# A change to a kernel

A Trainium2 kernel in raw Bass. Each change is traced through the code before it is run; then its result is given, and at the end why.

## The inputs

From the reference program:

~~~python
kernel_name = 'mk_gnn_preln_d2_gnn_r8_1c6ff8'
~~~

The reference program's inputs, by name, type and shape:

~~~text
x: float32 [1250, 512]
src: int32 [41250]
dst: int32 [41250]
edge_attr_128: float32 [41250, 128]
edge_attr_20: float32 [41250, 20]
edge_attr_4: float32 [41250, 4]
edge_weight: float32 [41250]
L0_gnn_W1: float32 [512, 640]
L0_gnn_b1: float32 [512]
L0_gnn_W2: float32 [512, 512]
L0_gnn_b2: float32 [512]
L0_gnn_W_ih: float32 [1536, 512]
L0_gnn_W_hh: float32 [1536, 512]
L0_gnn_b_ih: float32 [1536]
L0_gnn_b_hh: float32 [1536]
L0_gnn_gamma: float32 [512]
L0_gnn_beta: float32 [512]
L0_gnn_run_mean: float32 [512]
L0_gnn_run_var: float32 [512]
L1_gnn_w_in2f_s: float32 [128, 32]
L1_gnn_w_in2f_v: float32 [128, 32]
L1_gnn_W1: float32 [20, 32]
L1_gnn_b1: float32 [32]
L1_gnn_W2: float32 [32, 192]
L1_gnn_b2: float32 [192]
L1_gnn_w_f2o1_s: float32 [64, 128]
L1_gnn_w_f2o1_v: float32 [64, 128]
L1_gnn_w_f2o2_s: float32 [128, 128]
L1_gnn_w_f2o2_v: float32 [128, 128]
~~~

## The kernel

This version passes the check below. Parts that the changes do not touch are left out, as marked.

~~~python
import concourse.bass as bass
from concourse import mybir
from contextlib import ExitStack
P = 128
N, HD, ED = 1250, 512, 128
KC = HD // P
F, R = 32, 20
NE = 41250
GT = 4
GE = GT * P
NG = -(-NE // GE)
NT = NG * GT
CU = 4
# ... lines 14 to 19 left out
NC = 250
NCH = N // NC
NTL = 125
NTT = N // NTL
CB = 9
ROW = 136
# ... lines 26 to 31 left out
GP = 656
GATES = (CI - 1) * GP
assert GATES >= 2 * KC * 3 * HD and NG == CI * CU + 1 and NG % MU == 0 and NG == 2 * CI + 1 + 2 * NCH * KC and NG == CB * (2 * NCH - 1)
def need(engine, semaphore, value):
# ... lines 36 to 42 stand in the diff
        def sb(name, shape, dt=f32):
            return ctx.enter_context(nc.sbuf_tensor(name, shape, dt))
        def sem(name):
            return ctx.enter_context(nc.semaphore(name))
        xT = sb("xT", [P, KC, N])
# ... lines 48 to 54 stand in the diff
        whh = big[:, KC * 3 * HD:2 * KC * 3 * HD].rearrange("p (k n) -> p k n", k=KC)
        b_ih = sb("b_ih", [P, 3 * KC])
        b_hh = sb("b_hh", [P, 3 * KC])
        b_rz = sb("b_rz", [P, 2 * KC])
        bn = sb("bn", [P, 4, KC])
        bn_scale = sb("bn_scale", [P, KC])
# ... lines 61 to 68 left out
        src0 = sb("src0", [P, NT], i32)
        dst0 = sb("dst0", [P, NT], i32)
        dstm = sb("dstm", [P, NT], i32)
        src_f = sb("src_f", [P, NT])
        rel = sb("rel", [P, NT])
        fine = sb("fine", [P, NT])
        coarse = sb("coarse", [P, NT])
        y4 = sb("y4", [P, NT, 4])
        base_i = sb("base_i", [P, NG], i32)
        base_f = sb("base_f", [P, NG])
        base2_f = sb("base2_f", [P, NG])
        base2_i = sb("base2_i", [P, NG], i32)
        first_key = sb("first_key", [1, NG, 2])
# ... lines 82 to 88 stand in the diff
        zero = sb("zero", [P, 1])
        lane = sb("lane", [P, 1], i32)
        lane_f = sb("lane_f", [P, 1])
        slot_f = sb("slot_f", [P, 1])
        rank_f = sb("rank_f", [P, 1])
        digit_i = sb("digit_i", [P, 4, 1], i32)
# ... lines 95 to 97 left out
        offsets = sb("offsets", [P, COARSE, NG])
        oh_fine = sb("oh_fine", [P, 2, GT, FINE], bf16)
        oh_coarse = sb("oh_coarse", [P, 2, GT, COARSE], bf16)
        fine_T = sb("fine_T", [P, 2, P])
        spread = sb("spread", [P, 2, GT, COARSE])
        lows = sb("lows", [P, 2, GT, COARSE])
# ... lines 104 to 113 stand in the diff
        hid = aux[HID:HID + F + 1, 0:2 * GE]
        hid_ones = aux[HID + F:HID + F + 1, 0:2 * GE]
        scratch = sb("scratch", [P, N])
        hid_abs = scratch[HID:HID + F, 0:2 * GE]
        frow_t = sb("frow_t", [P, 2, GT, ROW])
        oh = sb("oh", [P, 2, GT, W])
        oh_sum = sb("oh_sum", [P, 2, W])
        idx = sb("idx", [P, CU, GT], i32)
# ... lines 122 to 128 stand in the diff
        def tile_slot(u, j):
            s = GT * (u % 2) + j
            return work[:, s, :] if u < 2 else second[:, s, :]
        def slots(first, count, width):
            return work[:, first:first + count, :].rearrange("p a b -> p (a b)")[:, 0:width]
        dev = big[:, 0:KC * N].rearrange("p (k n) -> p k n", k=KC)
        sq = big[:, KC * N:2 * KC * N].rearrange("p (k n) -> p k n", k=KC)
        std = big[:, 2 * KC * N:2 * KC * N + N]
# ... lines 137 to 140 left out
        counts = work[:, 4:8, :].rearrange("p a b -> p (a b)").bitcast(bf16)[:, 0:COARSE * NG].rearrange("p (c g) -> p c g", g=NG)
        setup_i = [key_row[:, 0, 0:P], key_row[:, 0, P:2 * P]]
# ... lines 143 to 156 left out
        key2, rel2, left2 = fine, coarse, src_f
        acc2 = aggT[:, 0:3, :]
        banks = [ctx.enter_context(nc.psum_tensor(f"bank{b}", [P, 512], f32)) for b in range(6)]
# ... lines 160 to 166 left out
        P_d = nc.dram_tensor("P_d", (N, HD), f32, kind="Internal").ap()
        G_d = nc.dram_tensor("G_d", (N, P), f32, kind="Internal").ap()
        rows_d = nc.dram_tensor("rows_d", (NT * P, ROW), f32, kind="Internal").ap()
        x_loaded, weights_loaded, edges_loaded, w2_loaded, big_loaded, x_again = (
            sem(k) for k in ("x_loaded", "weights_loaded", "edges_loaded", "w2_loaded", "big_loaded", "x_again"))
        keys_loaded = sem("keys_loaded")
        zeroed, prep_done, iota_done, stored = (sem(k) for k in ("zeroed", "prep_done", "iota_done", "stored"))
        bn_var, bn_std, miss_sum, miss_total, flag_set, flag2_set, agg_ready, acc2_ready = (
            sem(k) for k in ("bn_var", "bn_std", "miss_sum", "miss_total", "flag_set", "flag2_set", "agg_ready", "acc2_ready"))
        dve_link, pool_passed, pe_passed = sem("dve_link"), sem("pool_passed"), sem("pe_passed")
        ln = [{k: sem(f"ln{l}_{k}") for k in ("mean", "dev", "sq", "var", "std", "rstd", "norm", "done")} for l in range(2)]
# ... lines 178 to 184 stand in the diff
            sem("f_" + k) for k in ("ld", "h", "abs", "exp", "ln", "pos", "hid", "w", "roww", "rowy", "st"))
        gathered = [sem(f"gathered{u}") for u in range(CU)]
        ea_s = [sem("ea_s0"), sem("ea_s1")]
        c_idx, c_e, c_add, c_relu, c_oh, c_seg, c_acc = (sem("c_" + k) for k in ("idx", "e", "add", "relu", "oh", "seg", "acc"))
        l_ld, l_e, l_add, l_relu, l_oh, l_seg, l_acc, l_gat, l_idx, l_key = (
            sem("l_" + k) for k in ("ld", "e", "add", "relu", "oh", "seg", "acc", "gat", "idx", "key"))
        n_ld, n_idx, n_gat, n_prod, n_msg, n_oh, n_seg, n_acc = (
# ... lines 192 to 198 stand in the diff
            sem("m_" + k) for k in ("base", "spread", "idx", "prod", "msg", "rel", "oh", "seg", "acc"))
        o_mm1, o_ev, o_abs, o_exp, o_ln, o_pos, o_ssp, o_mm2, o_out = (
            sem("o_" + k) for k in ("mm1", "ev", "abs", "exp", "ln", "pos", "ssp", "mm2", "out"))
        WL, EL = 19, 6
        def beside_turn(i):
            return i, 2 * i, 2, 128 * i
        last_turn = (CI, NG - 1, 1, 128 * CI)
# ... lines 206 to 211 left out
        def _(sp):
            def load(dst, name, done):
                sp.dma_start(dst, a[name]).then_inc(done, 16)
            load(xT[:, :, :], "xT", x_loaded)
            load(wbuf[:, :, :], "w1h", weights_loaded)
# ... lines 217 to 223 stand in the diff
                load(bn[:, k, :], name, weights_loaded)
            load(w_in[:, 0, :], "w_in_s", weights_loaded)
# ... lines 226 to 231 stand in the diff
            load(wo2[:, 0, :], "wo2s", weights_loaded)
            load(wo2[:, 1, :], "wo2v", weights_loaded)
            def store_table(l, dram, width):
                with sp.Fori(0, NTT // 2) as i:
                    for q in range(2):
                        sp.wait_ge(tb[l]["out"], 2 * i + q + 1)
# ... lines 238 to 244 stand in the diff
                need(sp, t_rank, s)
# ... lines 246 to 271 stand in the diff
                filter_load(*beside_step(n))
            store_table(1, G_d, P)
            sp.wait_ge(f_st, 64 * NG)
            sp.dma_start(first_key[0:1, :, :], rows_d[0:NT * P:GE, P + 4:P + 6].rearrange("(o g) k -> o g k", o=1)).then_inc(m_base, 16)
            sp.wait_ge(ln[1]["done"], NCH)
            def row_load(g, u):
                need(sp, m_msg, g - MU + 1)
                need(sp, m_rel, g - MU + 1)
                sp.dma_start(rows[u], rows_d[ds(g * GE, GE), :].rearrange("(t p) r -> p t r", p=P)).then_inc(m_ld[u], 16)
            for u in range(MU):
                row_load(u, u)
            with sp.Fori(1, NG // MU) as i:
                for u in range(MU):
                    row_load(MU * i + u, u)
            sp.wait_ge(flag2_set, 1)
            missed = sp.value_load(flag2[0:1, 0:1], min_val=0, max_val=NT * P)
            with sp.If(missed != 0):
                with sp.Fori(0, NT) as t:
                    sp.wait_ge(n_acc, MCH * t + 1)
                    sp.dma_start(rows[0][:, 0, :], rows_d[ds(t * P, P), :]).then_inc(n_ld, 16)
            for c, (n0, nn) in enumerate(PIECES):
                sp.wait_ge(o_out, c + 1)
                sp.dma_start(out[:, :, n0:n0 + nn], xT[:, :, n0:n0 + nn]).then_inc(stored, 16)
# ... lines 295 to 301 stand in the diff
            nc.gpsimd.memset(aggT[:, :, :], 0.0).then_inc(agg_zeroed, 1)
            gp.wait_ge(edges_loaded, 16 * EL)
            for q in range(2):
                gp.wait_ge(tb[0][f"st{q}"], 16 * (NTT // 2))
            gp.wait_ge(s_off, 1)
            def scatter(s, f, nq, st, part):
                if part == 0:
# ... lines 309 to 311 left out
                    gp.sem_inc(pool_passed, 1)
                for j in range(GT):
                    gp.indirect_dma_start(rows_d[:, :], bass.IndirectOffsetOnAxis(ap=place[:, part, j:j + 1], axis=0),
                                          frow_t[:, part, j, :], None).then_inc(f_st, 16)
            def gather(g, u):
# ... lines 317 to 319 left out
                gp.sem_inc(pool_passed, 1)
# ... lines 321 to 336 left out
            missed = gp.value_load(flag[0:1, 0:1], min_val=0, max_val=NT * P)
            with gp.If(missed != 0):
                gp.wait_ge(c_seg, NG)
                with gp.Fori(0, NT) as t:
                    gp.wait_ge(l_acc, LCH * t + 1)
                    nc.gpsimd.tensor_copy(idx[:, 0, 0:1], src0[:, ds(t, 1)]).then_inc(l_idx, 1)
                    gp.wait_ge(l_idx, t + 1)
                    gp.sem_inc(pool_passed, 1)
# ... lines 345 to 349 left out
            for q in range(2):
                gp.wait_ge(tb[1][f"st{q}"], 16 * (NTT // 2))
            def gather2(g, u, n):
                need(gp, m_msg, g - MR + 1)
                gp.wait_ge(m_idx, g + 1)
                gp.sem_inc(pool_passed, 1)
# ... lines 356 to 364 left out
            missed = gp.value_load(flag2[0:1, 0:1], min_val=0, max_val=NT * P)
            with gp.If(missed != 0):
                with gp.Fori(0, NT) as t:
                    gp.wait_ge(n_acc, MCH * t + 1)
                    gp.wait_ge(n_ld, 16 * (t + 1))
                    gp.sem_inc(pool_passed, 1)
                    nc.gpsimd.tensor_copy(idx[:, 0, 0:1], rows[0][:, 0, P + 5:P + 6]).then_inc(n_idx, 1)
                    gp.wait_ge(n_idx, t + 1)
                    gp.sem_inc(pool_passed, 1)
# ... lines 374 to 376 left out
        def _(act):
            s = nc.scalar
            def norm_and_table(l, width, scale):
# ... lines 380 to 385 left out
                def rectify(c):
                    act.wait_ge(ln[l]["norm"], c + 1)
                    s.activation(hT[:, :, ds(c * NC, NC)], dev[:, :, ds(c * NC, NC)], ACT.Relu).then_inc(ln[l]["done"], 1)
                    act.wait_ge(ln[l]["done"], c + 1)
                    for q in range(2):
                        need(act, tb[l]["mm"], 2 * c + q - 1)
                        s.activation(stage[q][:, :, 0:NTL], hT[:, :, ds((2 * c + q) * NTL, NTL)], ACT.Copy).then_inc(tb[l]["stage"], 1)
                def tiles_out(c):
                    for q in range(2):
                        act.wait_ge(tb[l]["mm"], 2 * c + q + 1)
                        need(act, tb[l][f"st{q}"], 16 * c)
                        s.activation(tab[q][0:NTL, 0:width], banks[2 + q][0:NTL, 0:width], ACT.Copy, scale=scale).then_inc(tb[l]["out"], 1)
# ... lines 398 to 419 left out
            act.dma_start(base_i[:, :], a["base"].broadcast_to([P, NG])).then_inc(edges_loaded, 16)
            act.wait_ge(prep_done, 1)
            norm_and_table(0, HD, 1.0)
            act.wait_ge(bn_var, 1)
            s.activation(bn_scale[:, :], bn_scale[:, :], ACT.Sqrt).then_inc(bn_std, 1)
            act.wait_ge(weights_loaded, 16 * WL)
            s.preload_act_table_set("natural_log_exp_and_others")
            def fine_out(k, f, nq, st):
                act.wait_ge(t_tr, k + 1)
                need(act, t_look, k)
                s.activation(fine_T[:, 0:nq, :].rearrange("p q e -> p (q e)"), turned[:, 0:nq * P], ACT.Copy).then_inc(t_fT, 1)
            def hidden_abs(k, f, nq, st):
                h = hid_abs[:, 0:nq * GE]
                act.wait_ge(f_h, k + 1)
                need(act, f_hid, k)
                s.activation(h, pair_banks[HID:HID + F, 0:nq * GE], ACT.Abs, bias=fb1).then_inc(f_abs, 1)
            def hidden_exp(k, f, nq, st):
                h = hid_abs[:, 0:nq * GE]
                act.wait_ge(f_abs, k + 1)
                s.activation(h, h, ACT.Exp, scale=-1.0).then_inc(f_exp, 1)
            def hidden_ln(k, f, nq, st):
                h = hid_abs[:, 0:nq * GE]
                act.wait_ge(f_exp, k + 1)
                s.activation(h, h, ACT.Ln, bias=1.0).then_inc(f_ln, 1)
            def filters_out(k, f, nq, st):
                act.wait_ge(f_w, k + 1)
# ... lines 446 to 451 stand in the diff
                    s.activation(tile_slot(u, j), tile_slot(u, j), ACT.Relu).then_inc(c_relu, 1)
# ... lines 453 to 468 stand in the diff
                turn(i)
            relu(NG - 1, 0, range(GT))
            fine_out(*last_turn)
            hidden_abs(*last_turn)
            hidden_exp(*last_turn)
            hidden_ln(*last_turn)
            filters_out(*last_turn)
            act.wait_ge(flag_set, 1)
# ... lines 477 to 482 stand in the diff
                act.wait_ge(d_mm2, c + 1)
                for j in range(KC):
                    last = s.activation(agg2[:, j, :], banks[j // 2][:, 256 * (j % 2):256 * (j % 2) + NC], ACT.Copy)
# ... lines 486 to 506 left out
            def targets(g, u, n):
                act.wait_ge(m_ld[u], 16 * n)
                need(act, m_gat[u % MR], 64 * (gather_uses(u, n) - 1))
                s.activation(idx[:, u % MR, :], rows[u][:, :, P + 5], ACT.Copy).then_inc(m_idx, 1)
# ... lines 511 to 532 left out
        def _(dve):
            v = nc.vector
            chain = [0]
            def link(ins):
                chain[0] += 1
                ins.then_inc(dve_link, 1)
                dve.wait_ge(dve_link, chain[0])
# ... lines 540 to 545 left out
            v.memset(hid_ones, 1.0).then_inc(prep_done, 1)
            dve.wait_ge(iota_done, 2)
# ... lines 548 to 553 left out
            def layer_norm(l, beside):
                def less_mean(c):
                    dve.wait_ge(ln[l]["mean"], c + 1)
                    v.tensor_tensor(dev[:, :, ds(c * NC, NC)], xT[:, :, ds(c * NC, NC)], banks[0][:, 0:NC].unsqueeze(1).broadcast_to([P, KC, NC]),
                                    ALU.subtract).then_inc(ln[l]["dev"], 1)
                def scaled(c):
# ... lines 560 to 563 left out
                    v.tensor_tensor(dev[:, :, ds(c * NC, NC)], dev[:, :, ds(c * NC, NC)], r.unsqueeze(1).broadcast_to([P, KC, NC]), ALU.mult).then_inc(ln[l]["norm"], 1)
# ... lines 565 to 591 left out
            v.tensor_reduce(n_left[:, :], in_win, AX.X, ALU.add).then_inc(miss_sum, 1)
            dve.wait_ge(weights_loaded, 16 * WL)
# ... lines 594 to 596 left out
            v.tensor_scalar(bn_scale[:, :], bn[:, 3, :], BN_EPS, None, ALU.add).then_inc(bn_var, 1)
            dve.wait_ge(x_loaded, 16)
            def batch_hots(n, q):
                need(dve, s_count, n - 1)
                tiles = ds(n * CB * GT, CB * GT)
                v.tensor_tensor(hot_f[q], iota[:, 0:FINE].unsqueeze(1).broadcast_to([P, CB * GT, FINE]),
                                fine[:, tiles].unsqueeze(2).broadcast_to([P, CB * GT, FINE]), ALU.is_equal)
                v.tensor_tensor(hot_c[q], iota[:, 0:COARSE].unsqueeze(1).broadcast_to([P, CB * GT, COARSE]),
                                coarse[:, tiles].unsqueeze(2).broadcast_to([P, CB * GT, COARSE]), ALU.is_equal).then_inc(s_oh, 1)
# ... lines 606 to 608 left out
            def count_beside(c):
                batch_hots(2 * c, 0)
                if not isinstance(c, int) or c > 0:
                    count_out(2 * c - 1, 1)
                if not isinstance(c, int) or c < NCH - 1:
# ... lines 614 to 619 stand in the diff
            v.tensor_scalar(earlier[:, :], iota[:, 0:P], lane_f[:, :], None, ALU.is_lt)
            v.tensor_scalar(own_tile[:, :], iota[:, 0:GT], slot_f[:, :], None, ALU.is_equal)
# ... lines 622 to 627 stand in the diff
                v.tensor_tensor(oh_coarse[:, q:q + nq, :, :].rearrange("p q t k -> p (q t) k"), iota[:, 0:COARSE].unsqueeze(1).broadcast_to([P, nq * GT, COARSE]),
                                coarse[:, ds(g * GT, nq * GT)].unsqueeze(2).broadcast_to([P, nq * GT, COARSE]), ALU.is_equal).then_inc(done, 1)
            dve.wait_ge(s_hist, 2 * NCH - 1)
            flat_off, flat_cnt = offsets[:, :, :].rearrange("p c g -> p (c g)"), counts.rearrange("p c g -> p (c g)")
            v.tensor_reduce(total, counts, AX.X, ALU.add)
            link(v.tensor_tensor_scan(flat_off, flat_cnt, zero[:, :].broadcast_to([P, COARSE * NG]), 0.0, ALU.add, ALU.add))
            link(v.tensor_tensor(flat_off, flat_off, flat_cnt, ALU.subtract))
# ... lines 635 to 638 left out
            link(v.tensor_tensor(offsets[:, :, :], offsets[:, :, :], lead.unsqueeze(2).broadcast_to([P, COARSE, NG]), ALU.add))
            dve.wait_ge(bn_std, 1)
            link(v.reciprocal(bn_shift[:, :], bn_scale[:, :]))
            link(v.tensor_tensor(bn_scale[:, :], bn_shift[:, :], bn[:, 0, :], ALU.mult))
            link(v.tensor_tensor(bn_shift[:, :], bn_scale[:, :], bn[:, 2, :], ALU.mult))
            link(v.tensor_tensor(bn_shift[:, :], bn[:, 1, :], bn_shift[:, :], ALU.subtract))
# ... lines 645 to 647 left out
            def hots(s, f, nq, st):
                need(dve, t_tr, s)
                need(dve, t_low, 2 * s)
                one_hots(f, 0, nq, t_oh)
                need(dve, t_look, s)
# ... lines 653 to 666 stand in the diff
                                oh_coarse[:, 0:nq, :, :], ALU.mult).then_inc(t_low, 1)
                dve.wait_ge(t_low, 2 * s + 1)
                v.tensor_reduce(before[:, 0:nq, :], lows[:, 0:nq, :, :], AX.X, ALU.add).then_inc(t_low, 1)
            def hidden_max(s, f, nq, st):
                dve.wait_ge(f_abs, s + 1)
                need(dve, f_w, s)
                v.tensor_scalar(hid[0:F, 0:nq * GE], pair_banks[HID:HID + F, 0:nq * GE], fb1, 0.0, ALU.add, ALU.max).then_inc(f_pos, 1)
            def hidden_sum(s, f, nq, st):
                dve.wait_ge(f_pos, s + 1)
                dve.wait_ge(f_ln, s + 1)
                h = hid[0:F, 0:nq * GE]
                v.scalar_tensor_tensor(h, h, -LOG2, hid_abs[:, 0:nq * GE], ALU.add, ALU.add).then_inc(f_hid, 1)
            def settle(s, f, nq, st):
                need(dve, f_st, st)
                row = frow_t[:, 0:nq, :, :].rearrange("p q t r -> p (q t) r")
                v.tensor_copy(row[:, :, P:P + 4], y4[:, ds(f * GT, nq * GT), :])
                v.tensor_copy(row[:, :, P + 4], src_f[:, ds(f * GT, nq * GT)])
                v.tensor_copy(row[:, :, P + 5], dst0[:, ds(f * GT, nq * GT)]).then_inc(f_rowy, 1)
                dve.wait_ge(t_low, 2 * s + 2)
                dve.wait_ge(t_rank, s + 1)
                v.tensor_tensor(place[:, 0:nq, :], before[:, 0:nq, :], rank[:, 0:nq, :], ALU.add).then_inc(t_place, 1)
            def windows(g, u):
                need(dve, c_seg, g - 1)
                v.tensor_tensor(oh[:, u % 2, :, :], iota[:, 0:W].unsqueeze(1).broadcast_to([P, GT, W]),
# ... lines 691 to 696 stand in the diff
                        dve.wait_ge(gathered[u], 64 * n)
                    dve.wait_ge(c_e, GT * g + j + 1)
                    v.tensor_tensor(tile_slot(u, j), tile_slot(u, j), banks[j][:, :], ALU.add).then_inc(c_add, 1)
            def take_up(g, u):
                dve.wait_ge(c_seg, g + 1)
                need(dve, c_acc, 2 * g)
                if isinstance(g, int) and g == 0:
                    dve.wait_ge(agg_zeroed, 1)
                base = dve.value_load(base_i[0:1, ds(g, 1)], min_val=0, max_val=N - 1)
                v.tensor_tensor(aggT[:, :, ds(base, W)], aggT[:, :, ds(base, W)], seg[u % 2], ALU.add).then_inc(c_acc, 1)
                v.tensor_tensor(degree[:, ds(base, W)], degree[:, ds(base, W)], seg_deg[u % 2], ALU.add).then_inc(c_acc, 1)
            def block_of(g, u, n, begin, middle, end, first=False):
                windows(g, u)
# ... lines 710 to 715 stand in the diff
                end()
            def nothing():
                pass
            def turn(i):
                item = beside_turn(i)
                block_of(CU * i, 0, i + 1, lambda: hots(*item), nothing, lambda: ranks(*item, 0), isinstance(i, int))
# ... lines 722 to 727 stand in the diff
            block_of(NG - 1, 0, CI + 1, lambda: hots(*last_turn), nothing, lambda: ranks(*last_turn, 0))
            take_up(NG - 1, 0)
            own_offset(*last_turn)
            hidden_max(*last_turn)
            hidden_sum(*last_turn)
            settle(*last_turn)
            dve.wait_ge(c_acc, 2 * NG)
            missed = dve.value_load(flag[0:1, 0:1], min_val=0, max_val=NT * P)
# ... lines 736 to 742 stand in the diff
                    v.tensor_scalar(before[:, 0, 0:1], rel_t, 0.0, None, ALU.is_lt)
                    v.tensor_scalar(before[:, 0, 1:2], rel_t, float(W), None, ALU.is_ge)
                    v.tensor_scalar(before[:, 0, 2:3], dst_t, 1.0, None, ALU.add).then_inc(l_key, 1)
                    dve.wait_ge(l_key, 3 * t + 1)
                    v.tensor_tensor(before[:, 0, 3:4], before[:, 0, 0:1], before[:, 0, 1:2], ALU.add).then_inc(l_key, 1)
# ... lines 748 to 754 stand in the diff
                    for k in range(LCH):
                        dve.wait_ge(l_seg, LCH * t + k + 1)
                        for b, (n0, nn) in enumerate(PIECES):
                            if k < KC:
                                last = v.tensor_tensor(aggT[:, k, n0:n0 + nn], aggT[:, k, n0:n0 + nn], banks[1 + b][:, 0:nn], ALU.add)
                            else:
                                last = v.tensor_tensor(degree[:, n0:n0 + nn], degree[:, n0:n0 + nn], banks[1 + b][0:1, 0:nn], ALU.add)
                        last.then_inc(l_acc, 1)
                dve.wait_ge(l_acc, LCH * NT + 1)
            v.memset(zero[:, :], 0.0).then_inc(agg_ready, 1)
            dve.wait_ge(x_again, 16)
            with dve.Fori(0, NCH) as c:
                for j in range(KC):
                    q, n = j % 2, KC * c + j
                    x1, h = xT[:, j, ds(c * NC, NC)], hT[:, j, ds(c * NC, NC)]
                    r, z = gate[q]
                    cnd, dif = cand[q]
# ... lines 772 to 778 left out
                    settle(*item)
                    dve.wait_ge(d_sig, n + 1)
                    dve.wait_ge(d_n, n + 1)
                    v.scalar_tensor_tensor(cnd, banks[3 + 2 * q][:, 256:256 + NC], b_hh[:, 2 * KC + j:2 * KC + j + 1], r, ALU.add, ALU.mult).then_inc(d_hn, 1)
# ... lines 783 to 796 stand in the diff
            link(v.memset(acc2, 0.0))
            dve.wait_ge(m_spread, 1)
            link(v.tensor_scalar(base2_f[:, :], banks[7][:, 0:NG], float(N - 1), None, ALU.min))
            link(v.tensor_copy(base2_i[:, :], base2_f[:, :]))
            v.tensor_scalar(base2_f[:, :], base2_f[:, :], -1.0, None, ALU.mult).then_inc(m_start, 1)
            def messages(row, ft, m, pr, t, prod_sem, prod_n, done):
# ... lines 803 to 816 left out
                v.tensor_tensor(p3, vec, over_c(flt[3]), ALU.mult).then_inc(prod_sem, 1)
# ... lines 818 to 821 left out
                v.tensor_tensor(mb[:, :, :, 1], p3, ys.unsqueeze(3).broadcast_to([P, t, 3, F]), ALU.mult).then_inc(done, 1)
            def message_dve(g, u, n):
                dve.wait_ge(m_rel, g + 1)
                need(dve, m_seg, g - MR + 1)
                v.tensor_tensor(oh2[:, u % MR, :, :], iota[:, 0:W2].unsqueeze(1).broadcast_to([P, GT, W2]),
                                rel2[:, ds(g * GT, GT)].unsqueeze(2).broadcast_to([P, GT, W2]), ALU.is_equal).then_inc(m_oh, 1)
# ... lines 828 to 831 left out
            def take_up2(g, u):
                dve.wait_ge(m_seg, g + 1)
                need(dve, m_acc, g)
                base = dve.value_load(base2_i[0:1, ds(g, 1)], min_val=0, max_val=N - 1)
                v.tensor_tensor(acc2[:, :, ds(base, W2)], acc2[:, :, ds(base, W2)], seg2[u % MR], ALU.add).then_inc(m_acc, 1)
# ... lines 837 to 844 left out
            take_up2(NG - 2, MU - 2)
            take_up2(NG - 1, MU - 1)
            dve.wait_ge(m_acc, NG)
            v.tensor_scalar(in_win, rel2[:, :], float(W2), None, ALU.is_ge)
            link(v.tensor_scalar(left2[:, :], key2[:, :], float(N), None, ALU.is_lt))
            link(v.tensor_tensor(in_win, in_win, left2[:, :], ALU.mult))
            v.tensor_reduce(n_left[:, :], in_win, AX.X, ALU.add).then_inc(miss_sum, 1)
            link(v.tensor_scalar(left2[:, :], key2[:, :], 1.0, None, ALU.add))
            link(v.tensor_tensor(left2[:, :], left2[:, :], in_win, ALU.mult))
            link(v.tensor_scalar(left2[:, :], left2[:, :], -1.0, None, ALU.add))
            dve.wait_ge(miss_total, 2)
            v.tensor_copy(flag2[0:1, 0:1], banks[7][0:1, 0:1]).then_inc(flag2_set, 1)
# ... lines 857 to 868 stand in the diff
                        for b, (n0, nn) in enumerate(PIECES):
                            last = v.tensor_tensor(acc2[rows_k, k, n0:n0 + nn], acc2[rows_k, k, n0:n0 + nn], banks[1 + b][rows_k, 0:nn], ALU.add)
                        last.then_inc(n_acc, 1)
                dve.wait_ge(n_acc, MCH * NT + 1)
            v.memset(zero[:, :], 0.0).then_inc(acc2_ready, 1)
            for c, (n0, nn) in enumerate(PIECES):
                dve.wait_ge(o_abs, c + 1)
                need(dve, o_mm2, c)
                u = work[:, 1, 0:nn]
                v.tensor_scalar(u, banks[0][:, 0:nn], 0.125, 0.0, ALU.mult, ALU.max).then_inc(o_pos, 1)
                dve.wait_ge(o_pos, c + 1)
                dve.wait_ge(o_ln, c + 1)
                v.scalar_tensor_tensor(u, u, -LOG2, work[:, 0, 0:nn], ALU.add, ALU.add).then_inc(o_ssp, 1)
# ... lines 882 to 887 left out
        def _(pe):
            mm = nc.tensor.matmul
# ... lines 890 to 900 left out
            def table_tile(l, t, q):
                pe.wait_ge(tb[l]["stage"], t + 1)
# ... lines 903 to 910 left out
                last.then_inc(tb[l]["mm"], 1)
# ... lines 912 to 938 left out
            pe.wait_ge(prep_done, 1)
            pe.wait_ge(x_loaded, 16)
            pe.wait_ge(weights_loaded, 16 * WL)
            norm_and_table(0, lambda c, half: count(2 * c + half, half))
            pe.wait_ge(s_set, 1)
            mm(banks[7][:, 0:COARSE], others, start_c, start=True, stop=False)
            mm(banks[7][:, 0:COARSE], behind, total, start=False, stop=True).then_inc(s_corr, 1)
            pe.wait_ge(miss_sum, 1)
# ... lines 947 to 952 stand in the diff
                pe.wait_ge(t_oh, s + 1)
                need(pe, f_roww, s)
                for q in range(nq):
                    last = nc.tensor.transpose(turned[:, q * P:(q + 1) * P], oh_fine[:, q, :, :].rearrange("p t k -> p (t k)"), ident[:, :])
                last.then_inc(t_tr, 1)
            def look(s, f, nq, st):
                pe.wait_ge(t_spread, s + 1)
                pe.wait_ge(t_fT, s + 1)
                for q in range(nq):
                    last = mm(looked[:, q * GT * COARSE:(q + 1) * GT * COARSE], fine_T[:, q, :],
                              spread[:, q, :, :].rearrange("p t c -> p (t c)"), start=True, stop=True)
                last.then_inc(t_look, 1)
            def hidden_product(s, f, nq, st):
                pe.wait_ge(t_low, 2 * s + 1)
                pe.wait_ge(f_ld, 16 * s + 16)
                pe.sem_inc(pe_passed, 1)
                for q in range(nq):
                    last = mm(pair_banks[HID:HID + F, q * GE:(q + 1) * GE], fw1, feat_in[:, q * GE:(q + 1) * GE], start=True, stop=True)
                last.then_inc(f_h, 1)
            def filter_product(s, f, nq, st):
                pe.wait_ge(f_hid, s + 1)
# ... lines 974 to 984 stand in the diff
                    need(pe, c_acc, 2 * (g - 1))
                pe.wait_ge(c_relu, GT * g + j + 1)
                for k in range(KC):
                    mm(seg[u % 2][:, k, :], tile_slot(u, j)[:, k * P:(k + 1) * P], oh[:, u % 2, j, :],
                       start=(j == 0 and k == 0), stop=(j == GT - 1), skip_group_check=True)
                if j == GT - 1:
                    mm(seg_deg[u % 2], ones[:, 0:1], oh_sum[:, u % 2, :], start=False, stop=True, skip_group_check=True).then_inc(c_seg, 1)
            def block_of(g, u, n, tiles, first=False):
                for j in tiles:
                    edge_product(g, u, n, j)
                    if not first:
                        segment(g - 1, (u - 1) % CU, j)
            def turn(i):
# ... lines 998 to 1009 left out
                block_of(CU * i + 3, 3, 2 * i + 2, range(2, GT))
# ... lines 1011 to 1013 left out
            block_of(NG - 1, 0, 2 * CI + 1, range(GT))
            turn_fine(*last_turn)
            for j in range(GT):
                segment(NG - 1, 0, j)
            look(*last_turn)
            hidden_product(*last_turn)
            filter_product(*last_turn)
            pe.wait_ge(flag_set, 1)
            missed = pe.value_load(flag[0:1, 0:1], min_val=0, max_val=NT * P)
# ... lines 1023 to 1030 stand in the diff
                        if k:
                            pe.wait_ge(l_acc, LCH * t + k + 1)
                        for b, (n0, nn) in enumerate(PIECES):
                            if k < KC:
                                last = mm(banks[1 + b][:, 0:nn], work[:, 0, k * P:(k + 1) * P], ohf[:, n0:n0 + nn], start=True, stop=True)
                            else:
                                last = mm(banks[1 + b][0:1, 0:nn], ones[:, 0:1], ohf[:, n0:n0 + nn], start=True, stop=True)
                        last.then_inc(l_seg, 1)
            pe.wait_ge(agg_ready, 1)
            pe.wait_ge(w2_loaded, 32)
# ... lines 1041 to 1076 left out
            pe.wait_ge(tb[1]["out"], NTT)
            pe.wait_ge(m_base, 16)
            mm(banks[7][:, 0:NG], ones[0:1, :], first_key[0:1, :, 0], start=True, stop=True).then_inc(m_spread, 1)
# ... lines 1080 to 1095 left out
            mm(banks[7][:, 0:1], ones[:, :], n_left[:, :], start=True, stop=True).then_inc(miss_total, 1)
            pe.wait_ge(flag2_set, 1)
            missed = pe.value_load(flag2[0:1, 0:1], min_val=0, max_val=NT * P)
            with pe.If(missed != 0):
                with pe.Fori(0, NT) as t:
                    pe.wait_ge(n_msg, t + 1)
                    pe.wait_ge(n_oh, t + 1)
                    for k in range(MCH):
                        pe.wait_ge(n_acc, MCH * t + k + 1)
# ... lines 1105 to 1179 left out
~~~

## The check

Each version is built for the chip and then run in the instruction-level simulator with its race detector on. The run must end, and the outputs must be finite and agree with the reference within bounds. A version can fail by a data race, a semaphore race, a deadlock, NaN or inf, wrong values, a read of memory that it has not written, or a refusal by the build. The simulator fills memory that was never written with NaN and refuses most reads of bytes that still belong to an earlier tile. The race detector takes semaphore waits and drains, with what follows from them, as order. Queue order serves between TensorE's matmuls and transposes, except in the row-tile case below; on another engine it does not order a compute instruction's write after an earlier compute instruction's read, whatever the distance. It also counts as data races, when nothing orders them, two engines on one PSUM bank and 32-partition quadrant, reads included; two matmuls from different row tiles of one tiling mode into one bank and quadrant; and two Pool instructions in which different Q7 cores both read or both write the same 16 partitions, the cores being counted from each operand's start partition. A wait on an engine's compute instruction covers its earlier compute instructions. Most reads of SBUF or PSUM bytes last written under another tensor's name are refused, padding included.

## Change 1, to the kernel above

~~~diff
--- before.py
+++ after.py
@@ -36,7 +36,7 @@
     if not isinstance(value, int) or value > 0:
         engine.wait_ge(semaphore, value)
 def graph_kernel(nc, a, out):
-    f32, i32, bf16 = mybir.dt.float32, mybir.dt.int32, mybir.dt.bfloat16
+    f32, i32, bf16, f32r = mybir.dt.float32, mybir.dt.int32, mybir.dt.bfloat16, mybir.dt.float32r
     ALU, ACT, AX = mybir.AluOpType, mybir.ActivationFunctionType, mybir.AxisListType
     ds = bass.ds
     with ExitStack() as ctx:
@@ -48,7 +48,7 @@
         hT = sb("hT", [P, KC, N])
         aggT = sb("aggT", [P, KC, NW])
         wbuf = sb("wbuf", [P, KC, HD])
-        w1e = sb("w1e", [P, HD])
+        w1e = [sb("w1e_high", [P, HD], f32r), sb("w1e_low", [P, HD], f32r)]
         bias_row = sb("bias_row", [1, HD])
         big = sb("big", [P, GATES])
         wih = big[:, 0:KC * 3 * HD].rearrange("p (k n) -> p k n", k=KC)
@@ -82,7 +82,7 @@
         n_left = sb("n_left", [P, 1])
         flag = sb("flag", [1, 1], i32)
         flag2 = sb("flag2", [1, 1], i32)
-        iota = sb("iota", [P, N])
+        iota = sb("iota", [P, P])
         ones = sb("ones", [P, P])
         onesm = sb("onesm", [P, P])
         epsb = sb("epsb", [P, 1])
@@ -104,10 +104,11 @@
         rank = sb("rank", [P, 2, GT])
         before = sb("before", [P, 2, GT])
         place = sb("place", [P, 2, GT], i32)
-        eq = sb("eq", [P, 2, GT, P], bf16)
+        eq = sb("eq", [P, GT, P], bf16)
         key_row = sb("key_row", [P, 2, GE], i32)
         work = sb("work", [P, 8, HD])
-        ea = sb("ea", [P, 2, GE])
+        ea_high = sb("ea_high", [P, 2, GE], f32r)
+        ea_low = sb("ea_low", [P, 2, GE], f32r)
         aux = sb("aux", [P, NW])
         degree = aux[0:1, :]
         feat_in = aux[INP:INP + R, 0:2 * GE]
@@ -122,7 +123,10 @@
         in_win, tmp_e, srck = scratch[:, 0:NT], scratch[:, NT:2 * NT], scratch[:, 2 * NT:3 * NT].bitcast(i32)
         spare = offsets[:, :, :].rearrange("p c g -> p (c g)")
         dst_f, rcut = spare[:, 0:NT], spare[:, NT:2 * NT]
-        scratch_i = hT[:, 0, :].bitcast(i32)
+        ea = wbuf[:, 0:2, :]
+        wide_iota = wbuf[:, :, :].rearrange("p k n -> p (k n)")[:, GE:GE + N]
+        w1e_raw = frow_t[:, :, :, :].rearrange("p q t r -> p (q t r)")[:, 512:512 + HD]
+        scratch_i = hT[:, 0, 0:P].bitcast(i32)
         ohf = scratch
         eq_f = frow_t[:, :, :, :].rearrange("p q t r -> p (q t r)")
         second = xT[:, :, :].rearrange("p k n -> p (k n)")[:, 0:8 * HD].rearrange("p (s n) -> p s n", s=8)
@@ -178,7 +182,8 @@
         tb = [{k: sem(f"tab{l}_{k}") for k in ("stage", "mm", "out", "st0", "st1")} for l in range(2)]
         s_oh, s_count, s_hist, s_set, s_corr, s_off = (sem("s_" + k) for k in ("oh", "count", "hist", "set", "corr", "off"))
         s_lead = sem("s_lead")
-        agg_zeroed = sem("agg_zeroed")
+        agg_zeroed, t_half = sem("agg_zeroed"), sem("t_half")
+        c_high, c_low, w_low, l_high, l_low = (sem(k) for k in ("c_high", "c_low", "w_low", "l_high", "l_low"))
         t_key, t_oh, t_tr, t_fT, t_spread, t_look, t_low, t_place, t_rank = (
             sem("t_" + k) for k in ("key", "oh", "tr", "fT", "spread", "look", "low", "place", "rank"))
         f_ld, f_h, f_abs, f_exp, f_ln, f_pos, f_hid, f_w, f_roww, f_rowy, f_st = (
@@ -192,7 +197,7 @@
             sem("n_" + k) for k in ("ld", "idx", "gat", "prod", "msg", "oh", "seg", "acc"))
         d_mm2, d_agg2, d_rz, d_n, d_sig, d_hn, d_t, d_tanh, d_x1 = (
             sem("d_" + k) for k in ("mm2", "agg2", "rz", "n", "sig", "hn", "t", "tanh", "x1"))
-        d_s = [sem(f"d_s{k}") for k in range(4)]
+        d_s = sem("d_s")
         m_ld, m_gat = [sem(f"m_ld{u}") for u in range(MU)], [sem(f"m_gat{u}") for u in range(MR)]
         m_start = sem("m_start")
         m_base, m_spread, m_idx, m_prod, m_msg, m_rel, m_oh, m_seg, m_acc = (
@@ -217,7 +222,6 @@
             load(bias_row[:, :], "b1", weights_loaded)
             load(b_ih[:, :], "b_ih", weights_loaded)
             load(b_hh[:, :], "b_hh", weights_loaded)
-            load(w1e[:, :], "w1e", weights_loaded)
             load(fw1, "fw1", weights_loaded)
             load(fb1, "fb1", weights_loaded)
             for k, name in enumerate(("gamma", "beta", "run_mean", "run_var")):
@@ -226,6 +230,8 @@
             load(w_in[:, 1, :], "w_in_v", weights_loaded)
             load(fw2, "fw2", weights_loaded)
             load(wo1s[:, :], "wo1s", weights_loaded)
+            sp.wait_ge(prep_done, 1)
+            load(w1e_raw, "w1e", weights_loaded)
             sp.wait_ge(zeroed, 1)
             load(wo1v[0:64, 0, :], "wo1v", weights_loaded)
             load(wo1v[64:128, 1, :], "wo1v", weights_loaded)
@@ -238,7 +244,6 @@
                         sp.dma_start(dram[ds((2 * i + q) * NTL, NTL), :], tab[q][0:NTL, 0:width]).then_inc(tb[l][f"st{q}"], 16)
             store_table(0, P_d, HD)
             load(bias_row[:, :], "b2", w2_loaded)
-            load(wbuf[:, :, :], "w2", w2_loaded)
             def filter_load(s, f, nq, st):
                 need(sp, f_h, s)
                 sp.dma_start(feat_in[:, 0:nq * GE], a["fT"][:, ds(f * GE, nq * GE)]).then_inc(f_ld, 16)
@@ -246,26 +251,31 @@
                 sp.dma_start(key_row[:, 0:nq, :].rearrange("p q e -> p (q e)"),
                              a["keys"][:, ds(f * GE, nq * GE)].broadcast_to([P, nq * GE])).then_inc(t_key, 16)
             def edge_load(g, u):
-                need(sp, c_e, GT * (g - 1))
+                need(sp, c_low, g - 1)
                 sp.dma_start(ea[:, u % 2, :], a["eaT"][:, ds(g * GE, GE)]).then_inc(ea_s[u % 2], 16)
             def turn(i):
                 for u in range(CU):
                     edge_load(CU * i + u, u)
                     if u == 1:
                         filter_load(*beside_turn(i))
+            sp.wait_ge(tb[0]["mm"], NTT)
             sp.wait_ge(s_off, 1)
             turn(0)
             with sp.Fori(1, CI) as i:
                 turn(i)
             edge_load(NG - 1, 0)
             filter_load(*last_turn)
-            sp.wait_ge(c_e, NT)
+            sp.wait_ge(c_low, NG)
             sp.wait_ge(flag_set, 1)
             missed = sp.value_load(flag[0:1, 0:1], min_val=0, max_val=NT * P)
             with sp.If(missed != 0):
                 with sp.Fori(0, NT) as t:
                     sp.wait_ge(l_acc, LCH * t + 1)
                     sp.dma_start(ea[:, 0, 0:P], a["eaT"][:, ds(t * P, P)]).then_inc(l_ld, 16)
+            sp.wait_ge(c_e, NT)
+            with sp.If(missed != 0):
+                sp.wait_ge(l_e, NT)
+            load(wbuf[:, :, :], "w2", w2_loaded)
             sp.wait_ge(c_seg, NG)
             load(xT[:, :, :], "xT", x_again)
             with sp.Fori(0, NCH * KC) as n:
@@ -295,7 +305,7 @@
             sp.wait_ge(stored, 16 * len(PIECES))
         @block.gpsimd
         def _(gp):
-            nc.gpsimd.iota(scratch_i, pattern=[[1, N]], base=0, channel_multiplier=0).then_inc(iota_done, 1)
+            nc.gpsimd.iota(scratch_i, pattern=[[1, P]], base=0, channel_multiplier=0).then_inc(iota_done, 1)
             nc.gpsimd.iota(lane[:, :], pattern=[[0, 1]], base=0, channel_multiplier=1).then_inc(iota_done, 1)
             nc.gpsimd.memset(wo1v[:, :, :], 0.0).then_inc(zeroed, 1)
             gp.wait_ge(s_count, 2 * NCH - 1)
@@ -446,6 +456,10 @@
                 act.wait_ge(f_rowy, k + 1)
                 s.activation(frow_t[:, 0:nq, :, 0:P], pair_banks[:, 0:nq * GE].rearrange("p (q t r) -> p q t r", q=nq, t=GT),
                              ACT.Copy).then_inc(f_roww, 1)
+            def high(g, u, n):
+                act.wait_ge(ea_s[u % 2], 16 * n)
+                need(act, c_e, GT * (g - 1))
+                s.activation(ea_high[:, u % 2, :], ea[:, u % 2, :], ACT.Copy).then_inc(c_high, 1)
             def relu(g, u, tiles):
                 for j in tiles:
                     act.wait_ge(c_add, GT * g + j + 1)
@@ -453,16 +467,23 @@
             def turn(i):
                 item = beside_turn(i)
                 relu(CU * i, 0, range(2))
+                high(CU * i + 1, 1, 2 * i + 1)
                 fine_out(*item)
                 relu(CU * i, 0, range(2, GT))
-                relu(CU * i + 1, 1, range(GT))
+                relu(CU * i + 1, 1, range(2))
+                high(CU * i + 2, 2, 2 * i + 2)
+                relu(CU * i + 1, 1, range(2, GT))
                 hidden_abs(*item)
                 hidden_exp(*item)
                 relu(CU * i + 2, 2, range(2))
+                high(CU * i + 3, 3, 2 * i + 2)
                 hidden_ln(*item)
                 relu(CU * i + 2, 2, range(2, GT))
-                relu(CU * i + 3, 3, range(GT))
+                relu(CU * i + 3, 3, range(2))
+                high(CU * i + 4, 0, 2 * i + 3)
+                relu(CU * i + 3, 3, range(2, GT))
                 filters_out(*item)
+            high(0, 0, 1)
             turn(0)
             with act.Fori(1, CI) as i:
                 act.dma_start(big[:, ds((i - 1) * GP, GP)], a["gates"][:, ds((i - 1) * GP, GP)]).then_inc(big_loaded, 16)
@@ -477,6 +498,8 @@
             missed = act.value_load(flag[0:1, 0:1], min_val=0, max_val=NT * P)
             with act.If(missed != 0):
                 with act.Fori(0, NT) as t:
+                    act.wait_ge(l_ld, 16 * (t + 1))
+                    s.activation(ea_high[:, 0, 0:P], ea[:, 0, 0:P], ACT.Copy).then_inc(l_high, 1)
                     act.wait_ge(l_add, t + 1)
                     s.activation(work[:, 0, :], work[:, 0, :], ACT.Relu).then_inc(l_relu, 1)
             with act.Fori(0, NCH) as c:
@@ -614,6 +637,8 @@
                     batch_hots(2 * c + 1, 1)
                 count_out(2 * c, 0)
             layer_norm(0, count_beside)
+            link(v.tensor_copy(w1e[0][:, :], w1e_raw))
+            v.tensor_tensor(w1e[1][:, :], w1e_raw, w1e[0][:, :].bitcast(f32), ALU.subtract).then_inc(w_low, 1)
             v.tensor_copy(slot_f[:, :], digit_i[:, 1, :])
             link(v.scalar_tensor_tensor(rank_f[:, :], digit_i[:, 0, :], float(GT), digit_i[:, 1, :], ALU.mult, ALU.add))
             v.scalar_tensor_tensor(order, setup_i[0], float(GT), setup_i[1], ALU.mult, ALU.add)
@@ -622,6 +647,10 @@
             link(v.tensor_scalar(ident[:, :], iota[:, 0:P], lane_f[:, :], None, ALU.is_equal))
             v.tensor_scalar(behind, order, rank_f[:, :], None, ALU.is_gt)
             link(v.tensor_scalar(others, iota[:, 0:P], lane_f[:, :], None, ALU.not_equal))
+            def widen_iota():
+                for n in range(0, N, P):
+                    last = v.tensor_scalar(wide_iota[:, n:min(n + P, N)], iota[:, 0:min(P, N - n)], float(n), None, ALU.add)
+                return last
             def one_hots(g, q, nq, done):
                 v.tensor_tensor(oh_fine[:, q:q + nq, :, :].rearrange("p q t k -> p (q t) k"), iota[:, 0:FINE].unsqueeze(1).broadcast_to([P, nq * GT, FINE]),
                                 fine[:, ds(g * GT, nq * GT)].unsqueeze(2).broadcast_to([P, nq * GT, FINE]), ALU.is_equal)
@@ -653,14 +682,19 @@
                 v.tensor_tensor(spread[:, 0:nq, :, :], offsets[:, :, ds(f, nq)].rearrange("p c g -> p g c").unsqueeze(2).broadcast_to([P, nq, GT, COARSE]),
                                 own_tile[:, :].unsqueeze(1).unsqueeze(3).broadcast_to([P, nq, GT, COARSE]), ALU.mult).then_inc(t_spread, 1)
             def ranks(s, f, nq, st, q):
+                if q == 1:
+                    dve.wait_ge(t_half, s + 1)
                 if q == 0:
+                    if not isinstance(s, int) or s > 0:
+                        need(dve, t_rank, s)
                     need(dve, t_place, s)
                     dve.wait_ge(t_key, 16 * s + 16)
                 for j in range(GT):
-                    last = v.scalar_tensor_tensor(eq[:, q, j, :], key_row[:, q, j * P:(j + 1) * P], src_f[:, ds((f + q) * GT + j, 1)],
+                    last = v.scalar_tensor_tensor(eq[:, j, :], key_row[:, q, j * P:(j + 1) * P], src_f[:, ds((f + q) * GT + j, 1)],
                                                   earlier[:, :], ALU.is_equal, ALU.mult, accum_out=rank[:, q, j:j + 1])
-                if q == nq - 1:
-                    last.then_inc(t_rank, 1)
+                last.then_inc(t_rank if q == nq - 1 else t_half, 1)
+                if nq == 1:
+                    dve.sem_inc(t_half, 1)
             def own_offset(s, f, nq, st):
                 dve.wait_ge(t_look, s + 1)
                 v.tensor_tensor(lows[:, 0:nq, :, :], looked[:, 0:nq * GT * COARSE].rearrange("p (q t l) -> p q t l", q=nq, l=COARSE),
@@ -691,6 +725,10 @@
                                 rel[:, ds(g * GT, GT)].unsqueeze(2).broadcast_to([P, GT, W]), ALU.is_equal).then_inc(c_oh, 1)
                 dve.wait_ge(c_oh, 2 * g + 1)
                 v.tensor_reduce(oh_sum[:, u % 2, :], oh[:, u % 2, :, :].rearrange("p t w -> p w t"), AX.X, ALU.add).then_inc(c_oh, 1)
+            def low(g, u):
+                dve.wait_ge(c_high, g + 1)
+                need(dve, c_e, GT * (g - 1))
+                v.tensor_tensor(ea_low[:, u % 2, :], ea[:, u % 2, :], ea_high[:, u % 2, :].bitcast(f32), ALU.subtract).then_inc(c_low, 1)
             def add(g, u, n, tiles):
                 for j in tiles:
                     if j == 0:
@@ -710,6 +748,8 @@
                 begin()
                 add(g, u, n, range(2))
                 middle()
+                if not isinstance(g, int) or g < NG - 1:
+                    low(g + 1, u + 1)
                 add(g, u, n, range(2, GT))
                 if not first:
                     take_up(g - 1, u - 1)
@@ -722,6 +762,7 @@
                 block_of(CU * i + 1, 1, i + 1, lambda: own_offset(*item), nothing, lambda: ranks(*item, 1))
                 block_of(CU * i + 2, 2, i + 1, lambda: hidden_max(*item), nothing, nothing)
                 block_of(CU * i + 3, 3, i + 1, lambda: hidden_sum(*item), lambda: settle(*item), nothing)
+            low(0, 0)
             turn(0)
             with dve.Fori(1, CI) as i:
                 turn(i)
@@ -736,7 +777,8 @@
             with dve.If(missed != 0):
                 dve.wait_ge(t_place, CI + 1)
                 dve.wait_ge(f_hid, CI + 1)
-                dve.sem_inc(l_acc, 1)
+                dve.wait_ge(c_low, NG)
+                widen_iota().then_inc(l_acc, 1)
                 with dve.Fori(0, NT) as t:
                     dve.wait_ge(l_acc, LCH * t + 1)
                     rel_t, dst_t = rel[:, ds(t, 1)], dstm[:, ds(t, 1)]
@@ -748,7 +790,9 @@
                     dve.wait_ge(l_key, 3 * t + 2)
                     v.tensor_scalar(before[:, 1, 0:1], before[:, 0, 2:3], before[:, 0, 3:4], -1.0, ALU.mult, ALU.add).then_inc(l_key, 1)
                     dve.wait_ge(l_key, 3 * t + 3)
-                    v.tensor_scalar(ohf[:, :], iota[:, :], before[:, 1, 0:1], None, ALU.is_equal).then_inc(l_oh, 1)
+                    v.tensor_scalar(ohf[:, :], wide_iota, before[:, 1, 0:1], None, ALU.is_equal).then_inc(l_oh, 1)
+                    dve.wait_ge(l_high, t + 1)
+                    v.tensor_tensor(ea_low[:, 0, 0:P], ea[:, 0, 0:P], ea_high[:, 0, 0:P].bitcast(f32), ALU.subtract).then_inc(l_low, 1)
                     dve.wait_ge(l_gat, 16 * (t + 1))
                     dve.wait_ge(l_e, t + 1)
                     v.tensor_tensor(work[:, 0, :], work[:, 0, :], banks[0][:, :], ALU.add).then_inc(l_add, 1)
@@ -783,14 +827,14 @@
                     dve.wait_ge(d_hn, n + 1)
                     v.tensor_tensor(cnd, cnd, banks[3 + 2 * q][:, 0:NC], ALU.add).then_inc(d_t, 1)
                     dve.wait_ge(d_tanh, n + 1)
-                    v.tensor_tensor(dif, h, cnd, ALU.subtract).then_inc(d_s[0], 1)
-                    dve.wait_ge(d_s[0], n + 1)
-                    v.tensor_tensor(dif, dif, z, ALU.mult).then_inc(d_s[1], 1)
-                    dve.wait_ge(d_s[1], n + 1)
-                    v.tensor_tensor(dif, dif, cnd, ALU.add).then_inc(d_s[2], 1)
-                    dve.wait_ge(d_s[2], n + 1)
-                    v.scalar_tensor_tensor(dif, dif, bn_scale[:, j:j + 1], x1, ALU.mult, ALU.add).then_inc(d_s[3], 1)
-                    dve.wait_ge(d_s[3], n + 1)
+                    v.tensor_tensor(dif, h, cnd, ALU.subtract).then_inc(d_s, 1)
+                    dve.wait_ge(d_s, 4 * n + 1)
+                    v.tensor_tensor(dif, dif, z, ALU.mult).then_inc(d_s, 1)
+                    dve.wait_ge(d_s, 4 * n + 2)
+                    v.tensor_tensor(dif, dif, cnd, ALU.add).then_inc(d_s, 1)
+                    dve.wait_ge(d_s, 4 * n + 3)
+                    v.scalar_tensor_tensor(dif, dif, bn_scale[:, j:j + 1], x1, ALU.mult, ALU.add).then_inc(d_s, 1)
+                    dve.wait_ge(d_s, 4 * n + 4)
                     v.scalar_tensor_tensor(x1, dif, bn_shift[:, j:j + 1], h, ALU.add, ALU.add).then_inc(d_x1, 1)
             dve.wait_ge(d_x1, NCH * KC)
             layer_norm(1, lambda c: None)
@@ -857,12 +901,12 @@
             dve.wait_ge(flag2_set, 1)
             missed = dve.value_load(flag2[0:1, 0:1], min_val=0, max_val=NT * P)
             with dve.If(missed != 0):
-                dve.sem_inc(n_acc, 1)
+                widen_iota().then_inc(n_acc, 1)
                 with dve.Fori(0, NT) as t:
                     dve.wait_ge(n_gat, 16 * (t + 1))
                     dve.wait_ge(n_acc, MCH * t + 1)
                     messages(rows[0][:, 0:1, :], feat[0][:, 0:1, :], msg[0][:, 0:1, :], prod[:, 0:1, :], 1, n_prod, t + 1, n_msg)
-                    v.tensor_scalar(ohf[:, :], iota[:, :], left2[:, ds(t, 1)], None, ALU.is_equal).then_inc(n_oh, 1)
+                    v.tensor_scalar(ohf[:, :], wide_iota, left2[:, ds(t, 1)], None, ALU.is_equal).then_inc(n_oh, 1)
                     for k in range(MCH):
                         dve.wait_ge(n_seg, MCH * t + k + 1)
                         rows_k = slice(0, P if k < 2 else MSG - 2 * P)
@@ -947,6 +991,7 @@
             pe.wait_ge(s_lead, 1)
             mm(banks[7][:, 64:65], ones[:, :], n_left[:, :], start=True, stop=True).then_inc(miss_total, 1)
             pe.wait_ge(flag_set, 1)
+            pe.wait_ge(w_low, 1)
             pe.wait_ge(tb[0]["out"], NTT)
             pe.wait_ge(s_hist, 2 * NCH - 1)
             def turn_fine(s, f, nq, st):
@@ -974,11 +1019,15 @@
                 for j in range(nq * GT):
                     last = mm(pair_banks[:, j * P:(j + 1) * P], hid[:, j * P:(j + 1) * P], fw2, start=True, stop=True)
                 last.then_inc(f_w, 1)
+            def split_product(bank, slot, edges):
+                mm(bank[:, :], ea_high[:, slot, edges], w1e[0][:, :], start=True, stop=False)
+                mm(bank[:, :], ea_high[:, slot, edges], w1e[1][:, :], start=False, stop=False)
+                return mm(bank[:, :], ea_low[:, slot, edges], w1e[0][:, :], start=False, stop=True)
             def edge_product(g, u, n, j):
                 if j == 0:
-                    pe.wait_ge(ea_s[u % 2], 16 * n)
+                    pe.wait_ge(c_low, g + 1)
                 need(pe, c_add, GT * (g - 1) + j + 1)
-                mm(banks[j][:, :], ea[:, u % 2, j * P:(j + 1) * P], w1e[:, :], start=True, stop=True).then_inc(c_e, 1)
+                split_product(banks[j], u % 2, slice(j * P, (j + 1) * P)).then_inc(c_e, 1)
             def segment(g, u, j):
                 if j == 0:
                     pe.wait_ge(c_oh, 2 * g + 2)
@@ -1023,8 +1072,8 @@
             with pe.If(missed != 0):
                 with pe.Fori(0, NT) as t:
                     pe.wait_ge(l_acc, LCH * t + 1)
-                    pe.wait_ge(l_ld, 16 * (t + 1))
-                    mm(banks[0][:, :], ea[:, 0, 0:P], w1e[:, :], start=True, stop=True).then_inc(l_e, 1)
+                    pe.wait_ge(l_low, t + 1)
+                    split_product(banks[0], 0, slice(0, P)).then_inc(l_e, 1)
                     pe.wait_ge(l_oh, t + 1)
                     pe.wait_ge(l_relu, t + 1)
                     for k in range(LCH):
~~~

### Trace

1. Hunks in order.
   - `f32r` is added.
   - `w1e` becomes two f32r tensors.
   - `iota` shrinks to [P, P].
   - `eq` loses its q dimension.
   - `ea` becomes `ea_high`/`ea_low` (f32r), plus a view of `wbuf[:, 0:2, :]`. New views are `wide_iota` (`wbuf` columns 512 to 1761) and `w1e_raw` (`frow_t` columns 512 to 1023). `scratch_i` narrows.
   - Semaphores: six added (`t_half`, `c_high`, `c_low`, `w_low`, `l_high`, `l_low`); the four `d_s` become one.
   - SP: the `w1e` load moves behind `prep_done`, the `w2` load moves behind the edge phase, and edge loads wait on `c_low`.
   - Pool: iota pattern P.
   - ACT: `high`, and a copy in the miss path.
   - DVE: the `w1e` split, `widen_iota`, `ranks` with `t_half`, `low`, `d_s` counts.
   - PE: `w_low`, and `split_product` of three matmuls.

2. Space and semaphores. Bytes per partition: `w1e` +2048, `iota` -4488, `eq` -1024, edge operands +4096. The net is +632, and the full total cannot be formed because tensor lines are left out. Semaphores: +6 -3 = +3; the printed names come to around 150, against 256 in the Trainium skill's overview. Neither gives a visible refusal.

3. Weight count. One `load(w1e...)` is removed and one added, so `16 * WL` with 19 still holds. Can `sp.wait_ge(prep_done, 1)` cycle? DVE raises `prep_done` on the `hid_ones` memset, before its own `weights_loaded` wait. The lines just before that memset are left out, but ACT and PE also start from this signal. No cycle is printed.

4. `w1e_raw`. The bytes are DMA-written under `frow_t` and read under `frow_t`, after DVE has waited `16 * WL`. The copy into `w1e[0]` is linked, and the subtraction reads it through `.bitcast(f32)`. PE waits `w_low`, covering both. Can `settle` overwrite `frow_t` while the subtraction still reads it? DVE queue order would not suffice, but several later `link(...)` calls wait on later DVE instructions, which covers the read. ACT writes follow `f_rowy`. Left-out lines may use `eq_f`; the printed ones show no clash.

5. `iota`. Printed uses take FINE, COARSE, W, W2, P and GT columns. The two N-wide reads now take `wide_iota`. `widen_iota` runs n = 0, 128, ..., 1152; the last piece is min(128, 98) = 98 columns, so all 1250 are written. The Pool iota fills `scratch_i` at the matching width P.

6. `wbuf` as edge buffer. PE reads w1h there until the table tiles finish; SP waits `tb[0]["mm"]` at NTT = 10 before the first edge load. NG = 81, CI = 20. `edge_load(g)` needs `c_low` at g-1, so low(g-2), the last reader of that slot, is done. low(g-2) had waited for high(g-2), so the ACT read is covered too.

7. Counts for `high`. Slot 1 receives g = 1, 3, 5: at g = 4i+1 that is load 2i+1, and at 4i+3 load 2i+2. Slot 0 at 4i+2 is load 2i+2, and at 4i+4 load 2i+3. For i = 0: 1, 2, 2, 3. For i = 10: g = 41 gives 21, g = 44 gives 23. For i = 19: g = 80 gives 41. All match the arguments. Each `ea_s` has one load in flight, since the next awaits the low of the previous one; this respects the Trainium skill's DMA page, under which only the full 16 proves landing.

8. Reuse of `ea_high` and `ea_low`. Both need `c_e` at GT*(g-1), the products through g-2, which used the same slot. g = 0 and 1 need none. `c_high` and `c_low` each rise once per g, in order, to 81. PE waits `c_low` at g+1, which implies high(g).

9. Does the pipeline cycle? In block g, DVE adds tiles 0 and 1, then `low(g+1)` waits high(g+1). ACT issues that after `relu(g, range(2))`, which those adds satisfy. Block 4i+2: high(4i+3) sits after `hidden_abs` and `hidden_exp`; DVE's `hidden_max` already waits `f_abs` in that block. Block 4i+3: high(4i+4) follows `hidden_ln`; DVE's `hidden_sum` already waits `f_ln`. `filters_out`, needing `settle`, comes later on ACT, and `settle` precedes the low.
   SP: load 4i+2 sits behind `filter_load(i)`, which needs `f_h` and `t_rank` of item i-1, both finished in turn i-1. Load 4i+2 also needs low(4i), issued in block 4i-1. No circle. In block 80 `low` is skipped, and total lows are 1 + 80 = 81. At the start, high(0) waits a load gated on `s_off`; PE's first product waits low(0), and nothing printed asks the reverse.

10. `ranks`. For nq = 2, q = 0 raises `t_half` and q = 1 waits s+1 before rewriting `eq`, then raises `t_rank`; the next q = 0 waits `t_rank` at s. In the last turn nq = 1: q = 0 raises `t_rank` to 21 and `sem_inc` lifts `t_half`, which nobody awaits afterwards. `key_row` reload still needs `t_rank`. Closed.

11. `split_product`. Stationary and moving operands are both f32r, written by ACT or DVE with f32r outputs, so rounding occurs at production. start, neither, stop over one bank form one group; `first_mm` appears once, as the Trainium skill's PSUM page requires. Only low times low is dropped, a second-order term. `c_e` still rises once per tile, on the third matmul.

12. Miss path. DVE waits `c_low` at 81 before widening over ea slot 1: loads, ACT reads and DVE reads there are done. Trip 0: `l_acc` = 1, SP loads ea columns 0 to 127, clear of `wide_iota` at 512. ACT high, DVE low, PE product follow through `l_ld`, `l_high`, `l_low`, `l_e`. Trip t reuse: SP waits `l_acc` LCH*t+1, which DVE raises after `l_e` t, so `ea`, `ea_high` and `ea_low` are free. DVE does not wait `l_e` before `l_low`, so no cycle.

13. `w2` into `wbuf`. Without misses, `c_e` at NT implies all lows. With misses, `l_e` at NT implies `l_low` NT, and that DVE instruction follows the last `wide_iota` read. PE's `w2_loaded` at 32 still counts bias plus w2. In the second miss path widening overwrites w2; DVE has waited for later PE segments through `m_seg`, covering PE's reads of w2. `n_acc` rises from the last piece, and DVE waits it before reading.

14. `d_s`: 4n+1 to 4n+4, four DVE increments per n, each waited before the next. Exact.

15. Weighing. No certain fault was found. The riskiest access is the `w2` load over `wbuf` while `ea` or `wide_iota` may still be read; `sp.wait_ge(c_e, NT)` and `sp.wait_ge(l_e, NT)` close it. Residual doubt lies in left-out uses of `frow_t` and in the +632 bytes. The forecast is a pass.

Verdict before the run: it passes the check (chance of passing: 80 in 100).

### Result

The version passed the check.

## Why change 1 passed

A near version deadlocked:

~~~text
DeadlockException: Deadlock detected!
simulate(): machine quiescent with 40 timeline(s) still parked — deadlock:
  Core 0: DVE waits for an instruction of its own.
  The program has branches, so an instruction said to be still to come may never run.
  Core 0: DVE is stuck at I-6391 (FusedRegOps, just before kernel.py:693): t_half (Sem156) is 21 and must be >= 22. DVE I-2939 (Tenso
~~~

From that version to this one:

~~~diff
--- before.py
+++ after.py
@@ -694,4 +694,6 @@
                                                   earlier[:, :], ALU.is_equal, ALU.mult, accum_out=rank[:, q, j:j + 1])
                 last.then_inc(t_rank if q == nq - 1 else t_half, 1)
+                if nq == 1:
+                    dve.sem_inc(t_half, 1)
             def own_offset(s, f, nq, st):
                 dve.wait_ge(t_look, s + 1)
~~~

The filter items do not end at `last_turn`. The assert gives `NG == 2 * CI + 1 + 2 * NCH * KC`: 81 = 40 + 1 + 40, so CI = 20 and NCH * KC = 20. SP's `with sp.Fori(0, NCH * KC) as n:` and DVE's `settle(*item)` in the gate loop show 20 further items, s = 21 to 40; the `ranks` calls there stand in left-out lines.

Each item must leave `t_half` one higher, because the q = 1 half waits `dve.wait_ge(t_half, s + 1)`. Items 0 to 19 raise it to 20. Item 20 has nq = 1, so its only half raises `t_rank`. Without the added lines `t_half` stays at 20; item 21's q = 0 raises it to 21, and its q = 1 asks for 22. The message prints exactly that: 21, "must be >= 22", with DVE waiting for an instruction of its own.

`if nq == 1:` with `dve.sem_inc(t_half, 1)` supplies the missing count: 21 after item 20, 22 after item 21's first half. The increment cannot let a wait through early, since no wait falls between and item 21 needs both. The rule comes from the code: a cumulative wait for `s + 1` needs one increment per s.

On a chip. No chip run of this version is shown, and a pass in the simulator leaves that open.

The trace in hindsight. Step 10 touched the deciding place but misread it. Its "which nobody awaits afterwards" is false: items 21 to 40 follow, and item 21 waits for `t_half` at 22, which the increment at item 20 makes reachable. Its values, `t_rank` 21 and the eq reuse by `t_half` and `t_rank`, recount correctly. Step 15 did not name this as the riskiest place. Step 11's "so rounding occurs at production" is a guess. Step 4 rested on left-out uses of `frow_t`, and step 3 on left-out lines before the memset. The pass settles, for the simulator, the doubts over `frow_t` and the 632 bytes.

To carry over. When a cumulative wait such as `s + 1` is added to a helper whose short item skips the usual increment, count the semaphore past that item through every later call, using the trip-count assert to find how many items follow.
